# A change to a kernel

A Trainium2 kernel in Tile. Each change is traced through the code before it is run; then its result is given, and at the end why.

## The inputs

From the reference program:

~~~python
kernel_name = 'mk_cond_seq_d1_seqx_r2_3b6518'
_drawn_inputs = setup_inputs
def setup_inputs(seed: int=0):
    np.random.seed(seed)
    _w = jnp.asarray
    def _rec_inputs():
        import jax
        import jax.numpy as jnp
        _rk = jax.random.key(seed)
        x = -0.000125 + 0.9999 * jax.random.normal(jax.random.fold_in(_rk, 1), (4, 1024, 1024), jnp.float32)
        _lenS = 1024 - jax.random.randint(jax.random.fold_in(_rk, 7), (4,), 0, max(1, 1024 // 4) + 1, jnp.int32)
        _lenS2 = 1024 - jax.random.randint(jax.random.fold_in(_rk, 8), (4,), 0, max(1, 1024 // 4) + 1, jnp.int32)
        cond_2048 = 0.00782532 + 1.00527 * jax.random.normal(jax.random.fold_in(_rk, 11), (4, 1024), jnp.float32)
        return (x, cond_2048)
    x, cond_2048 = _rec_inputs()
    def _L0_cond_setup():
        import jax, jax.numpy as jnp
        import numpy as np
        B, T, LATENT, FFN, TEMB = (4, 2048, 128, 512, 1024)
        D = 8 * LATENT
        LN_EPS = 1e-05
        def _layernorm(h, g, b):
            mu = jnp.mean(h, axis=-1, keepdims=True)
            var = jnp.mean(jnp.square(h - mu), axis=-1, keepdims=True)
            return (h - mu) * jax.lax.rsqrt(var + LN_EPS) * g + b
        key = jax.random.key(seed)
        ks = jax.random.split(key, 12)
        s1 = 1.0 / np.sqrt(LATENT)
        s2 = 1.0 / np.sqrt(FFN)
        sd = 1.0 / np.sqrt(D)
        st = 1.0 / np.sqrt(TEMB)
        return {'x': jax.random.normal(ks[0], (B, T, D), dtype=jnp.float32), 'emb': jax.random.normal(ks[1], (B, TEMB), dtype=jnp.float32), 'W1': jax.random.uniform(ks[2], (8, LATENT, FFN), jnp.float32, -s1, s1), 'b1': jax.random.uniform(ks[3], (8, FFN), jnp.float32, -s1, s1), 'W2': jax.random.uniform(ks[4], (8, FFN, LATENT), jnp.float32, -s2, s2), 'b2': jax.random.uniform(ks[5], (8, LATENT), jnp.float32, -s2, s2), 'emb_W': jax.random.uniform(ks[6], (TEMB, 2 * D), jnp.float32, -st, st), 'emb_b': jax.random.uniform(ks[7], (2 * D,), jnp.float32, -st, st), 'ln_g': jnp.ones((D,), jnp.float32), 'ln_b': jnp.zeros((D,), jnp.float32), 'out_W': jax.random.uniform(ks[8], (D, D), jnp.float32, -sd, sd), 'out_b': jax.random.uniform(ks[9], (D,), jnp.float32, -sd, sd)}
    _L0_cond_all = _L0_cond_setup()
    _L0_cond_in = {k: v for k, v in _L0_cond_all.items() if k in ('W1', 'b1', 'W2', 'b2', 'emb_W', 'emb_b', 'ln_g', 'ln_b', 'out_W', 'out_b')}
    del _L0_cond_all
    return {'x': x, 'cond_2048': cond_2048, 'L0_cond_W1': _L0_cond_in['W1'], 'L0_cond_b1': _L0_cond_in['b1'], 'L0_cond_W2': _L0_cond_in['W2'], 'L0_cond_b2': _L0_cond_in['b2'], 'L0_cond_emb_W': _L0_cond_in['emb_W'], 'L0_cond_emb_b': _L0_cond_in['emb_b'], 'L0_cond_ln_g': _L0_cond_in['ln_g'], 'L0_cond_ln_b': _L0_cond_in['ln_b'], 'L0_cond_out_W': _L0_cond_in['out_W'], 'L0_cond_out_b': _L0_cond_in['out_b']}
def setup_inputs(seed=0):
    import zlib
    import numpy as np
    out = dict(_drawn_inputs(seed))
    spreads = {'L0_cond_ln_g': (1.0, 0.2), 'L0_cond_ln_b': (0.0, 0.1)}
    factors = {'L0_cond_emb_b': 6.371, 'L0_cond_out_b': 3.407}
    for name, (base, spread) in spreads.items():
        noise = np.random.default_rng([zlib.crc32(name.encode()), seed]).standard_normal(out[name].shape)
        drawn = base * np.exp(spread * noise) if base else spread * noise
        out[name] = jnp.asarray(drawn.astype(out[name].dtype))
    for name, factor in factors.items():
        out[name] = (out[name] * factor).astype(out[name].dtype)
    return out
~~~

## The kernel

This version passes the check below.

~~~python
from contextlib import ExitStack
import numpy as np
import concourse.bass as bass
import concourse.tile as tile
from concourse import mybir
from concourse._compat import with_exitstack
from concourse.masks import make_identity
F32 = mybir.dt.float32
FR = mybir.dt.float32r
AF = mybir.ActivationFunctionType
ALU = mybir.AluOpType
P = 128
T = 512
NT = 8
NE = 8
NF = 4
LAG = 3
C_B1, C_B2, C_G, C_LB, C_EB, C_OB, C_CO, C_END = 0, 32, 40, 48, 56, 72, 80, 112
@with_exitstack
def fused_kernel(ctx: ExitStack, tc: tile.TileContext, xT, w12, embw, outw, prm, out):
    nc = tc.nc
    PS = bass.MemoryType.PSUM
    wp = ctx.enter_context(tc.tile_pool(name="wp", bufs=1))
    sb = ctx.enter_context(tc.tile_pool(name="sb", bufs=2))
    p1 = ctx.enter_context(tc.tile_pool(name="p1", bufs=3, space=PS))
    p2 = ctx.enter_context(tc.tile_pool(name="p2", bufs=2, space=PS))
    po = ctx.enter_context(tc.tile_pool(name="po", bufs=2, space=PS))
    pq = ctx.enter_context(tc.tile_pool(name="pq", bufs=1, space=PS))
    par = wp.tile([P, C_END], F32, name="par")
    nc.sync.dma_start(out=par, in_=prm)
    eps = wp.tile([P, 1], F32, name="eps")
    nc.vector.memset(eps, 1e-5)
    onef = wp.tile([P, P], F32, name="onef")
    nc.vector.memset(onef, 1.0 / 1024.0)
    ones = wp.tile([P, P], FR, name="ones")
    nc.vector.tensor_copy(ones, onef)
    w1h, w1l, w2h, w2l = [], [], [], []
    owh, owl = [], []
    def split(hi, lo, src, eng_hi, eng_lo):
        if eng_hi is nc.scalar:
            nc.scalar.copy(hi, src)
        else:
            eng_hi.tensor_copy(hi, src)
        eng_lo.tensor_tensor(lo, src, hi.bitcast(F32), ALU.subtract)
    def load_w(e):
        for i, (hs, ls, nm) in enumerate(((w1h, w1l, "w1"), (w2h, w2l, "w2"))):
            raw = sb.tile([P, 512], F32, tag="hi", bufs=8, name=f"raw_{nm}_{e}")
            nc.sync.dma_start(out=raw, in_=w12[e, :, i * 512 : (i + 1) * 512])
            h = wp.tile([P, 512], FR, tag=f"{nm}h{e}", name=f"{nm}h_{e}")
            l = wp.tile([P, 512], FR, tag=f"{nm}l{e}", name=f"{nm}l_{e}")
            split(h, l, raw, nc.vector, nc.vector if e == 0 else nc.gpsimd)
            hs.append(h)
            ls.append(l)
    def load_ow(n):
        h = wp.tile([P, 1024], FR, tag="ow", bufs=16, name=f"owh_{n}")
        l = wp.tile([P, 1024], FR, tag="ow", bufs=16, name=f"owl_{n}")
        for i in range(2):
            raw = sb.tile([P, 512], F32, tag="hi", bufs=8, name=f"raw_ow_{n}_{i}")
            nc.sync.dma_start(out=raw, in_=outw[n, :, i * 512 : (i + 1) * 512])
            c = slice(i * 512, (i + 1) * 512)
            split(h[:, c], l[:, c], raw, nc.vector, nc.gpsimd)
        owh.append(h)
        owl.append(l)
    xcs = {}
    xq = {}
    def load_x(i):
        t, e = divmod(i, NE)
        xc = sb.tile([P, T], F32, tag="xc", bufs=2, name=f"xc_{i}")
        nc.sync.dma_start(out=xc, in_=xT[t, e])
        xcs[i] = xc
    def split_x(i):
        xc = xcs.pop(i)
        xh = sb.tile([P, T], FR, tag="xh", bufs=2, name=f"xh_{i}")
        xl = sb.tile([P, T], FR, tag="xl", bufs=2, name=f"xl_{i}")
        split(xh, xl, xc, nc.scalar, nc.vector)
        xq[i] = (xh, xl)
    def prefetch(i):
        if i + 2 < NT * NE:
            load_x(i + 2)
        if i + 1 < NT * NE:
            split_x(i + 1)
    sc = wp.tile([P, 8, 4], F32, name="sc")
    emb_ps = {}
    def emb_begin():
        nc.scalar.activation(sc.rearrange("p a b -> p (a b)"), par[:, C_CO:C_END], AF.Silu)
        emb_ps[0] = pq.tile([P, 512], F32, tag="q", name="emb_ps")
    def emb_step(kc):
        ps = emb_ps[0]
        ews = []
        for hf in range(2):
            ew = wp.tile([P, 1024], F32, tag="ow", bufs=16, name=f"ew_{kc}_{hf}")
            nc.sync.dma_start(out=ew, in_=embw[kc, :, hf * 1024 : (hf + 1) * 1024])
            ews.append(ew)
        for j in range(4):
            nc.tensor.matmul(
                ps[32 * j : 32 * j + 4, :],
                sc[:, kc, :],
                ews[j // 2][:, (j % 2) * 512 : (j % 2) * 512 + 512],
                start=(kc == 0),
                stop=(kc == 7),
                tile_position=(0, 32 * j),
                skip_group_check=True,
            )
    AB = wp.tile([P, 2, 8, 4], F32, name="AB")
    def emb_end():
        ident = sb.tile([P, P], F32, tag="g", name="ident")
        make_identity(nc, ident)
        eo = sb.tile([P, 512], F32, tag="g", name="eo")
        nc.vector.memset(eo, 0.0)
        ps = emb_ps.pop(0)
        for j in range(4):
            nc.vector.tensor_copy(eo[32 * j : 32 * j + 4, :], ps[32 * j : 32 * j + 4, :])
        tp = pq.tile([P, 512], F32, tag="q", name="emb_tp")
        for c in range(4):
            nc.tensor.transpose(tp[:, c * 128 : (c + 1) * 128], eo[:, c * 128 : (c + 1) * 128], ident)
        ss = sb.tile([P, 2, 8, 4], F32, tag="ss", bufs=1, name="ss")
        for k in range(2):
            for j in range(2):
                jj = 2 * k + j
                src = tp.rearrange("p (c q) -> p c q", c=4)[:, :, 32 * jj : 32 * jj + 4]
                nc.vector.tensor_tensor(
                    ss[:, k, 4 * j : 4 * j + 4, :],
                    src,
                    par[:, C_EB + 8 * k + 4 * j : C_EB + 8 * k + 4 * j + 4].unsqueeze(2).to_broadcast([P, 4, 4]),
                    ALU.add,
                )
        s1 = sb.tile([P, 8, 4], F32, tag="s1", bufs=1, name="s1")
        nc.vector.tensor_scalar(s1, ss[:, 0], 1.0, None, ALU.add)
        nc.vector.tensor_tensor(
            AB[:, 0], s1, par[:, C_G : C_G + 8].unsqueeze(2).to_broadcast([P, 8, 4]), ALU.mult
        )
        tmp = sb.tile([P, 8, 4], F32, tag="s2", bufs=1, name="tmpab")
        nc.vector.tensor_tensor(
            tmp, s1, par[:, C_LB : C_LB + 8].unsqueeze(2).to_broadcast([P, 8, 4]), ALU.mult
        )
        nc.vector.tensor_tensor(AB[:, 1], tmp, ss[:, 1], ALU.add)
    ys = {}
    accs = {}
    def ffn(t, hook):
        y = []
        ys[t] = y
        q = []
        cur = {}
        def second(e, fc, hh, hl):
            if fc == 0:
                cur["ps"] = p2.tile([P, T], F32, tag="f2", name=f"f2_{t}_{e}")
            ps = cur["ps"]
            c = slice(fc * P, (fc + 1) * P)
            nc.tensor.matmul(ps, w2h[e][:, c], hh, start=(fc == 0), stop=False)
            nc.tensor.matmul(ps, w2l[e][:, c], hh, start=False, stop=False)
            nc.tensor.matmul(ps, w2h[e][:, c], hl, start=False, stop=(fc == NF - 1))
            if fc == NF - 1:
                y.append(sb.tile([P, T], F32, tag="y", bufs=18, name=f"y_{t}_{e}"))
                nc.scalar.activation(y[e], ps, AF.Identity, bias=par[:, C_B2 + e : C_B2 + e + 1])
                if e == 1:
                    a = sb.tile([P, T], F32, tag="acc", bufs=1, name=f"acc_{t}")
                    accs[t] = a
                    nc.gpsimd.tensor_tensor(a, y[0], y[1], ALU.add)
                elif e > 1:
                    eng = nc.gpsimd if e < NE - 1 else nc.vector
                    eng.tensor_tensor(accs[t], accs[t], y[e], ALU.add)
        for e in range(NE):
            i = t * NE + e
            prefetch(i)
            xh, xl = xq.pop(i)
            for fc in range(NF):
                ps = p1.tile([P, T], F32, tag="f1", name=f"f1_{i}_{fc}")
                c = slice(fc * P, (fc + 1) * P)
                nc.tensor.matmul(ps, w1h[e][:, c], xh, start=True, stop=False)
                nc.tensor.matmul(ps, w1l[e][:, c], xh, start=False, stop=False)
                nc.tensor.matmul(ps, w1h[e][:, c], xl, start=False, stop=True)
                g = sb.tile([P, T], F32, tag="g", name=f"g_{i}_{fc}")
                nc.scalar.activation(g, ps, AF.Gelu, bias=par[:, C_B1 + e * NF + fc : C_B1 + e * NF + fc + 1])
                hh = sb.tile([P, T], FR, tag="hh", bufs=4, name=f"hh_{i}_{fc}")
                hl = sb.tile([P, T], FR, tag="hl", bufs=4, name=f"hl_{i}_{fc}")
                split(hh, hl, g, nc.scalar if fc % 4 == 3 else nc.vector, nc.vector)
                q.append((e, fc, hh, hl))
                if len(q) > LAG:
                    second(*q.pop(0))
            hook(e)
        while q:
            second(*q.pop(0))
    his = {}
    def split_s(t, d):
        s = ys[t][d]
        h = sb.tile([P, T], FR, tag="hi", bufs=8, name=f"hi_{t}_{d}")
        lo = sb.tile([P, T], FR, tag="y", bufs=18, name=f"lo_{t}_{d}")
        split(h, lo, s, nc.vector, nc.vector)
        his[(t, d)] = (h, lo)
    def stat(t, src, nm):
        sh = sb.tile([P, T], FR, tag="hh", bufs=4, name=f"sh_{nm}_{t}")
        sl = sb.tile([P, T], FR, tag="hl", bufs=4, name=f"sl_{nm}_{t}")
        split(sh, sl, src, nc.vector, nc.vector)
        ps = pq.tile([P, T], F32, tag="q", name=f"q_{nm}_{t}")
        nc.tensor.matmul(ps, ones, sh, start=True, stop=False)
        nc.tensor.matmul(ps, ones, sl, start=False, stop=True)
        return ps
    def ln_a(t):
        y = ys[t]
        mu = stat(t, accs.pop(t), "m")
        acc = sb.tile([P, T], F32, tag="acc", bufs=1, name=f"accv_{t}")
        accs[t] = acc
        for e in range(NE):
            nc.vector.tensor_tensor(y[e], y[e], mu, ALU.subtract)
            if e == 0:
                nc.scalar.activation(acc, y[e], AF.Square)
            else:
                sq = sb.tile([P, T], F32, tag="g", name=f"sq_{t}_{e}")
                nc.scalar.activation(sq, y[e], AF.Square)
                nc.vector.tensor_tensor(acc, acc, sq, ALU.add)
    def ln_b(t):
        y = ys[t]
        b = t // 2
        var = stat(t, accs.pop(t), "v")
        sd = sb.tile([P, T], F32, tag="g", name=f"sd_{t}")
        nc.scalar.activation(sd, var, AF.Sqrt, bias=eps)
        r = sb.tile([P, T], F32, tag="acc", bufs=1, name=f"r_{t}")
        nc.vector.reciprocal(r, sd)
        for e in range(NE):
            nc.vector.tensor_tensor(y[e], y[e], r, ALU.mult)
            nc.scalar.activation(
                y[e],
                y[e],
                AF.Silu,
                bias=AB[:, 1, e, b : b + 1],
                scale=AB[:, 0, e, b : b + 1],
            )
    def out_blk(t, n):
        xr = sb.tile([P, T], F32, tag="xr", bufs=3, name=f"xr_{t}_{n}")
        nc.sync.dma_start(out=xr, in_=xT[t, n])
        ps = po.tile([P, T], F32, tag="o", name=f"o_{t}_{n}")
        for d in range(NE):
            c = slice(d * P, (d + 1) * P)
            hi, lo = his[(t, d)]
            nc.tensor.matmul(ps, owh[n][:, c], hi, start=(d == 0), stop=False)
            nc.tensor.matmul(ps, owl[n][:, c], hi, start=False, stop=False)
            nc.tensor.matmul(ps, owh[n][:, c], lo, start=False, stop=(d == NE - 1))
        nc.vector.scalar_tensor_tensor(
            xr, ps, par[:, C_OB + n : C_OB + n + 1], xr, ALU.add, ALU.add
        )
        nc.sync.dma_start(out=out[t, n], in_=xr)
    load_x(0)
    load_w(0)
    load_x(1)
    split_x(0)
    emb_begin()
    def hook0(e):
        if e + 1 < NE:
            load_w(e + 1)
        emb_step(e)
    def hook1(e):
        if e == 0:
            emb_end()
            ln_a(0)
        if e == 1:
            ln_b(0)
        load_ow(e)
        if e == NE - 1:
            for d in range(NE):
                split_s(0, d)
    for t in range(NT):
        if t == 0:
            ffn(0, hook0)
            continue
        if t == 1:
            ffn(1, hook1)
        else:
            ffn(t, lambda e: split_s(t - 1, e))
        out_blk(t - 1, 0)
        ln_a(t)
        for n in (1, 2, 3):
            out_blk(t - 1, n)
        ln_b(t)
        for n in (4, 5, 6, 7):
            out_blk(t - 1, n)
    for d in range(NE):
        split_s(NT - 1, d)
    for n in range(NE):
        out_blk(NT - 1, n)
def kernel(**inputs):
    import concourse.bacc as bacc
    from concourse.bass_utils import run_bass_kernel_spmd
    a = {k: np.asarray(v) for k, v in inputs.items()}
    x = a["x"].reshape(NT, T, NE, P)
    xT = np.ascontiguousarray(x.transpose(0, 2, 3, 1))
    w1 = a["L0_cond_W1"]
    w2 = a["L0_cond_W2"].reshape(NE, NF, P, P).transpose(0, 2, 1, 3).reshape(NE, P, 512)
    w12 = np.ascontiguousarray(np.concatenate([w1, w2], axis=2))
    embw = np.ascontiguousarray(a["L0_cond_emb_W"].reshape(8, P, 2048))
    outw = np.ascontiguousarray(
        a["L0_cond_out_W"].reshape(NE, P, NE, P).transpose(2, 1, 0, 3).reshape(NE, P, 1024)
    )
    col = lambda v: np.asarray(v).reshape(-1, P).T
    prm = np.ascontiguousarray(
        np.concatenate(
            [
                col(a["L0_cond_b1"]),
                col(a["L0_cond_b2"]),
                col(a["L0_cond_ln_g"]),
                col(a["L0_cond_ln_b"]),
                col(a["L0_cond_emb_b"]),
                col(a["L0_cond_out_b"]),
                a["cond_2048"].reshape(4, 8, P).transpose(2, 1, 0).reshape(P, 32),
            ],
            axis=1,
        )
    )
    arrays = {"xT": xT, "w12": w12, "embw": embw, "outw": outw, "prm": prm}
    nc = bacc.Bacc("TRN2", target_bir_lowering=False, num_devices=1, dynamic_dma_scratch_size=512)
    args = [
        nc.dram_tensor(k, v.shape, mybir.dt.from_np(v.dtype), kind="ExternalInput").ap() for k, v in arrays.items()
    ]
    o = nc.dram_tensor("out_0_dram", (NT, NE, P, T), F32, kind="ExternalOutput").ap()
    with tile.TileContext(nc) as tc:
        fused_kernel(tc, *args, o)
    r = run_bass_kernel_spmd(nc, [arrays], core_ids=[0])
    got = np.asarray(r.results[0]["out_0_dram"])
    return np.ascontiguousarray(got.transpose(0, 3, 1, 2).reshape(4, 1024, 1024))
~~~

## The check

Each version is built for the chip and then run in the instruction-level simulator with its race detector on. The run must end, and the outputs must be finite and agree with the reference within bounds. A version can fail by a data race, a semaphore race, a deadlock, NaN or inf, wrong values, a read of memory that it has not written, or a refusal by the build. The simulator fills memory that was never written with NaN and refuses most reads of bytes that still belong to an earlier tile. Tile gives a tile its slot at its first write; tiles of one tag take their slots in the order in which the code first writes them, while other ready work may be reordered; a deadlock over slots is found when the kernel is built. The race detector takes semaphore waits and drains, with what follows from them, as order. Queue order serves between TensorE's matmuls and transposes, except in the row-tile case below; on another engine it does not order a compute instruction's write after an earlier compute instruction's read, whatever the distance. It also counts as data races, when nothing orders them, two engines on one PSUM bank and 32-partition quadrant, reads included; two matmuls from different row tiles of one tiling mode into one bank and quadrant; and two Pool instructions in which different Q7 cores both read or both write the same 16 partitions, the cores being counted from each operand's start partition. A wait on an engine's compute instruction covers its earlier compute instructions. Most reads of SBUF or PSUM bytes last written under another tensor's name are refused, padding included.

## Change 1, to the kernel above

~~~diff
--- before.py
+++ after.py
@@ -27,13 +27,15 @@
     po = ctx.enter_context(tc.tile_pool(name="po", bufs=2, space=PS))
     pq = ctx.enter_context(tc.tile_pool(name="pq", bufs=1, space=PS))
     par = wp.tile([P, C_END], F32, name="par")
-    nc.sync.dma_start(out=par, in_=prm)
     eps = wp.tile([P, 1], F32, name="eps")
     nc.vector.memset(eps, 1e-5)
     onef = wp.tile([P, P], F32, name="onef")
     nc.vector.memset(onef, 1.0 / 1024.0)
     ones = wp.tile([P, P], FR, name="ones")
     nc.vector.tensor_copy(ones, onef)
+    HH_ACT = (3,)
+    SHI_ENG = nc.vector
+    ACC_ENG = lambda e: nc.gpsimd if e < NE - 1 else nc.vector
     w1h, w1l, w2h, w2l = [], [], [], []
     owh, owl = [], []
     def split(hi, lo, src, eng_hi, eng_lo):
@@ -102,7 +104,7 @@
                 skip_group_check=True,
             )
     AB = wp.tile([P, 2, 8, 4], F32, name="AB")
-    def emb_end():
+    def emb_out():
         ident = sb.tile([P, P], F32, tag="g", name="ident")
         make_identity(nc, ident)
         eo = sb.tile([P, 512], F32, tag="g", name="eo")
@@ -110,7 +112,10 @@
         ps = emb_ps.pop(0)
         for j in range(4):
             nc.vector.tensor_copy(eo[32 * j : 32 * j + 4, :], ps[32 * j : 32 * j + 4, :])
-        tp = pq.tile([P, 512], F32, tag="q", name="emb_tp")
+        emb_ps[1] = (ident, eo)
+    def emb_tr():
+        ident, eo = emb_ps.pop(1)
+        tp = po.tile([P, 512], F32, tag="o", name="emb_tp")
         for c in range(4):
             nc.tensor.transpose(tp[:, c * 128 : (c + 1) * 128], eo[:, c * 128 : (c + 1) * 128], ident)
         ss = sb.tile([P, 2, 8, 4], F32, tag="ss", bufs=1, name="ss")
@@ -136,96 +141,88 @@
         nc.vector.tensor_tensor(AB[:, 1], tmp, ss[:, 1], ALU.add)
     ys = {}
     accs = {}
-    def ffn(t, hook):
-        y = []
-        ys[t] = y
-        q = []
-        cur = {}
-        def second(e, fc, hh, hl):
-            if fc == 0:
-                cur["ps"] = p2.tile([P, T], F32, tag="f2", name=f"f2_{t}_{e}")
-            ps = cur["ps"]
-            c = slice(fc * P, (fc + 1) * P)
-            nc.tensor.matmul(ps, w2h[e][:, c], hh, start=(fc == 0), stop=False)
-            nc.tensor.matmul(ps, w2l[e][:, c], hh, start=False, stop=False)
-            nc.tensor.matmul(ps, w2h[e][:, c], hl, start=False, stop=(fc == NF - 1))
-            if fc == NF - 1:
-                y.append(sb.tile([P, T], F32, tag="y", bufs=18, name=f"y_{t}_{e}"))
-                nc.scalar.activation(y[e], ps, AF.Identity, bias=par[:, C_B2 + e : C_B2 + e + 1])
-                if e == 1:
-                    a = sb.tile([P, T], F32, tag="acc", bufs=1, name=f"acc_{t}")
-                    accs[t] = a
-                    nc.gpsimd.tensor_tensor(a, y[0], y[1], ALU.add)
-                elif e > 1:
-                    eng = nc.gpsimd if e < NE - 1 else nc.vector
-                    eng.tensor_tensor(accs[t], accs[t], y[e], ALU.add)
-        for e in range(NE):
-            i = t * NE + e
-            prefetch(i)
-            xh, xl = xq.pop(i)
-            for fc in range(NF):
-                ps = p1.tile([P, T], F32, tag="f1", name=f"f1_{i}_{fc}")
-                c = slice(fc * P, (fc + 1) * P)
-                nc.tensor.matmul(ps, w1h[e][:, c], xh, start=True, stop=False)
-                nc.tensor.matmul(ps, w1l[e][:, c], xh, start=False, stop=False)
-                nc.tensor.matmul(ps, w1h[e][:, c], xl, start=False, stop=True)
-                g = sb.tile([P, T], F32, tag="g", name=f"g_{i}_{fc}")
-                nc.scalar.activation(g, ps, AF.Gelu, bias=par[:, C_B1 + e * NF + fc : C_B1 + e * NF + fc + 1])
-                hh = sb.tile([P, T], FR, tag="hh", bufs=4, name=f"hh_{i}_{fc}")
-                hl = sb.tile([P, T], FR, tag="hl", bufs=4, name=f"hl_{i}_{fc}")
-                split(hh, hl, g, nc.scalar if fc % 4 == 3 else nc.vector, nc.vector)
-                q.append((e, fc, hh, hl))
-                if len(q) > LAG:
-                    second(*q.pop(0))
-            hook(e)
-        while q:
-            second(*q.pop(0))
     his = {}
+    fq = {}
+    def f1(t, i):
+        e, fc = divmod(i, NF)
+        k = t * NE + e
+        if fc == 0:
+            prefetch(k)
+        xh, xl = xq[k] if fc < NF - 1 else xq.pop(k)
+        ps = p1.tile([P, T], F32, tag="f1", name=f"f1_{t}_{i}")
+        c = slice(fc * P, (fc + 1) * P)
+        nc.tensor.matmul(ps, w1h[e][:, c], xh, start=True, stop=False)
+        nc.tensor.matmul(ps, w1l[e][:, c], xh, start=False, stop=False)
+        nc.tensor.matmul(ps, w1h[e][:, c], xl, start=False, stop=True)
+        g = sb.tile([P, T], F32, tag="g", name=f"g_{t}_{i}")
+        nc.scalar.activation(g, ps, AF.Gelu, bias=par[:, C_B1 + i : C_B1 + i + 1])
+        hh = sb.tile([P, T], FR, tag="hh", bufs=4, name=f"hh_{t}_{i}")
+        hl = sb.tile([P, T], FR, tag="hl", bufs=4, name=f"hl_{t}_{i}")
+        split(hh, hl, g, nc.scalar if fc in HH_ACT else nc.vector, nc.vector)
+        fq[(t, i)] = (hh, hl)
+    f2ps = {}
+    def f2(t, i):
+        e, fc = divmod(i, NF)
+        hh, hl = fq.pop((t, i))
+        if fc == 0:
+            f2ps[t] = p2.tile([P, T], F32, tag="f2", name=f"f2_{t}_{e}")
+        ps = f2ps[t]
+        c = slice(fc * P, (fc + 1) * P)
+        nc.tensor.matmul(ps, w2h[e][:, c], hh, start=(fc == 0), stop=False)
+        nc.tensor.matmul(ps, w2l[e][:, c], hh, start=False, stop=False)
+        nc.tensor.matmul(ps, w2h[e][:, c], hl, start=False, stop=(fc == NF - 1))
+        if fc == NF - 1:
+            y = sb.tile([P, T], F32, tag="y", bufs=18, name=f"y_{t}_{e}")
+            ys[(t, e)] = y
+            nc.scalar.activation(y, ps, AF.Identity, bias=par[:, C_B2 + e : C_B2 + e + 1])
+            if e == 1:
+                accs[t] = sb.tile([P, T], F32, tag="acc", bufs=1, name=f"acc_{t}")
+                ACC_ENG(e).tensor_tensor(accs[t], ys[(t, 0)], y, ALU.add)
+            elif e > 1:
+                ACC_ENG(e).tensor_tensor(accs[t], accs[t], y, ALU.add)
     def split_s(t, d):
-        s = ys[t][d]
+        s = ys[(t, d)]
         h = sb.tile([P, T], FR, tag="hi", bufs=8, name=f"hi_{t}_{d}")
         lo = sb.tile([P, T], FR, tag="y", bufs=18, name=f"lo_{t}_{d}")
-        split(h, lo, s, nc.vector, nc.vector)
+        split(h, lo, s, nc.vector if t == 0 else SHI_ENG, nc.vector)
         his[(t, d)] = (h, lo)
-    def stat(t, src, nm):
+    def stat_split(t, nm):
+        src = accs.pop(t)
         sh = sb.tile([P, T], FR, tag="hh", bufs=4, name=f"sh_{nm}_{t}")
         sl = sb.tile([P, T], FR, tag="hl", bufs=4, name=f"sl_{nm}_{t}")
         split(sh, sl, src, nc.vector, nc.vector)
+        return sh, sl
+    def stat_mm(t, nm, hl):
         ps = pq.tile([P, T], F32, tag="q", name=f"q_{nm}_{t}")
-        nc.tensor.matmul(ps, ones, sh, start=True, stop=False)
-        nc.tensor.matmul(ps, ones, sl, start=False, stop=True)
+        nc.tensor.matmul(ps, ones, hl[0], start=True, stop=False)
+        nc.tensor.matmul(ps, ones, hl[1], start=False, stop=True)
         return ps
-    def ln_a(t):
-        y = ys[t]
-        mu = stat(t, accs.pop(t), "m")
-        acc = sb.tile([P, T], F32, tag="acc", bufs=1, name=f"accv_{t}")
-        accs[t] = acc
-        for e in range(NE):
-            nc.vector.tensor_tensor(y[e], y[e], mu, ALU.subtract)
-            if e == 0:
-                nc.scalar.activation(acc, y[e], AF.Square)
-            else:
-                sq = sb.tile([P, T], F32, tag="g", name=f"sq_{t}_{e}")
-                nc.scalar.activation(sq, y[e], AF.Square)
-                nc.vector.tensor_tensor(acc, acc, sq, ALU.add)
-    def ln_b(t):
-        y = ys[t]
-        b = t // 2
-        var = stat(t, accs.pop(t), "v")
+    def ln_center(t, mu, e):
+        y = ys[(t, e)]
+        if e == 0:
+            accs[t] = sb.tile([P, T], F32, tag="acc", bufs=1, name=f"accv_{t}")
+        acc = accs[t]
+        nc.vector.tensor_tensor(y, y, mu, ALU.subtract)
+        if e == 0:
+            nc.scalar.activation(acc, y, AF.Square)
+        else:
+            sq = sb.tile([P, T], F32, tag="g", name=f"sq_{t}_{e}")
+            nc.scalar.activation(sq, y, AF.Square)
+            nc.vector.tensor_tensor(acc, acc, sq, ALU.add)
+    def ln_rstd(t, var):
         sd = sb.tile([P, T], F32, tag="g", name=f"sd_{t}")
         nc.scalar.activation(sd, var, AF.Sqrt, bias=eps)
         r = sb.tile([P, T], F32, tag="acc", bufs=1, name=f"r_{t}")
         nc.vector.reciprocal(r, sd)
-        for e in range(NE):
-            nc.vector.tensor_tensor(y[e], y[e], r, ALU.mult)
-            nc.scalar.activation(
-                y[e],
-                y[e],
-                AF.Silu,
-                bias=AB[:, 1, e, b : b + 1],
-                scale=AB[:, 0, e, b : b + 1],
-            )
-    def out_blk(t, n):
+        return r
+    def ln_norm(t, r, e):
+        y = ys[(t, e)]
+        nc.vector.tensor_tensor(y, y, r, ALU.mult)
+    def ln_silu(t, e):
+        y = ys[(t, e)]
+        b = t // 2
+        nc.scalar.activation(y, y, AF.Silu, bias=AB[:, 1, e, b : b + 1], scale=AB[:, 0, e, b : b + 1])
+    def out_blk(t, n, cb):
         xr = sb.tile([P, T], F32, tag="xr", bufs=3, name=f"xr_{t}_{n}")
         nc.sync.dma_start(out=xr, in_=xT[t, n])
         ps = po.tile([P, T], F32, tag="o", name=f"o_{t}_{n}")
@@ -235,48 +232,90 @@
             nc.tensor.matmul(ps, owh[n][:, c], hi, start=(d == 0), stop=False)
             nc.tensor.matmul(ps, owl[n][:, c], hi, start=False, stop=False)
             nc.tensor.matmul(ps, owh[n][:, c], lo, start=False, stop=(d == NE - 1))
-        nc.vector.scalar_tensor_tensor(
-            xr, ps, par[:, C_OB + n : C_OB + n + 1], xr, ALU.add, ALU.add
-        )
-        nc.sync.dma_start(out=out[t, n], in_=xr)
+            if d == NE - 1:
+                nc.vector.scalar_tensor_tensor(
+                    xr, ps, par[:, C_OB + n : C_OB + n + 1], xr, ALU.add, ALU.add
+                )
+                nc.sync.dma_start(out=out[t, n], in_=xr)
+            cb(n, d)
     load_x(0)
     load_w(0)
+    nc.sync.dma_start(out=par, in_=prm)
     load_x(1)
     split_x(0)
     emb_begin()
-    def hook0(e):
-        if e + 1 < NE:
+    NI = NE * NF
+    for i in range(NI):
+        e, fc = divmod(i, NF)
+        if fc == 0 and e + 1 < NE:
             load_w(e + 1)
-        emb_step(e)
-    def hook1(e):
-        if e == 0:
-            emb_end()
-            ln_a(0)
-        if e == 1:
-            ln_b(0)
-        load_ow(e)
-        if e == NE - 1:
-            for d in range(NE):
-                split_s(0, d)
-    for t in range(NT):
-        if t == 0:
-            ffn(0, hook0)
-            continue
-        if t == 1:
-            ffn(1, hook1)
+        f1(0, i)
+        if i >= LAG:
+            f2(0, i - LAG)
+        if fc == 2:
+            emb_step(e)
+    st = {}
+    for i in range(NI):
+        e, fc = divmod(i, NF)
+        f1(1, i)
+        if i < LAG:
+            f2(0, NI - LAG + i)
         else:
-            ffn(t, lambda e: split_s(t - 1, e))
-        out_blk(t - 1, 0)
-        ln_a(t)
-        for n in (1, 2, 3):
-            out_blk(t - 1, n)
-        ln_b(t)
-        for n in (4, 5, 6, 7):
-            out_blk(t - 1, n)
+            f2(1, i - LAG)
+        if i == 1:
+            emb_out()
+        if i == 3:
+            st["m"] = stat_split(0, "m")
+        if i == 5:
+            emb_tr()
+            st["mu"] = stat_mm(0, "m", st["m"])
+        if fc == 0:
+            load_ow(e)
+        if 6 <= i < 14:
+            ln_center(0, st["mu"], i - 6)
+        if i == 14:
+            st["v"] = stat_split(0, "v")
+        if i == 16:
+            st["r"] = ln_rstd(0, stat_mm(0, "v", st["v"]))
+        if 20 <= i < 28:
+            ln_norm(0, st["r"], i - 20)
+    for d in range(NE):
+        ln_silu(0, d)
+        split_s(0, d)
+    for t in range(2, NT + 1):
+        st = {}
+        def cb(n, d):
+            j = n * NE + d
+            if t > NT:
+                return
+            if j in (1, 3, 5):
+                f2(t - 1, NI - LAG + j // 2)
+            if j == 5:
+                st["m"] = stat_split(t - 1, "m")
+            if j == 11:
+                st["mu"] = stat_mm(t - 1, "m", st["m"])
+                for e in range(NE):
+                    ln_center(t - 1, st["mu"], e)
+                st["v"] = stat_split(t - 1, "v")
+            if j == 32:
+                st["r"] = ln_rstd(t - 1, stat_mm(t - 1, "v", st["v"]))
+                for e in range(NE):
+                    ln_norm(t - 1, st["r"], e)
+                    ln_silu(t - 1, e)
+            if j >= 57 and j % 2 == 1 and j < 63 and t < NT:
+                f1(t, (j - 57) // 2)
+        for n in range(NE):
+            out_blk(t - 2, n, cb)
+        if t < NT:
+            for i in range(LAG, NI):
+                f1(t, i)
+                f2(t, i - LAG)
+                if i % 4 == 3:
+                    split_s(t - 1, i // 4)
     for d in range(NE):
         split_s(NT - 1, d)
     for n in range(NE):
-        out_blk(NT - 1, n)
+        out_blk(NT - 1, n, lambda n, d: None)
 def kernel(**inputs):
     import concourse.bacc as bacc
     from concourse.bass_utils import run_bass_kernel_spmd
~~~

### Trace

1. Hunks in order.
- Hunk 1: the `par` DMA leaves the top; constants `HH_ACT`, `SHI_ENG`, `ACC_ENG` are added.
- Hunks 2 and 3: `emb_end` becomes `emb_out` and `emb_tr`. `ident` and `eo` (tag "g", 2 slots) live across both, and `emb_tp` moves from pool `pq` tag "q" to pool `po` tag "o".
- Hunk 4: `ffn` becomes `f1` and `f2`. `ys` is keyed (t, e), and `stat`, `ln_a`, `ln_b` become smaller functions. Tags "f1", "f2", "g", "hh", "hl", "y" (18 slots), "acc" (1 slot) and "q" (1 slot) keep their sizes.
- Hunks 4 and 5: `out_blk` takes a callback. The driver is rewritten: LayerNorm of tile 0 is spread over the 32 trips of tile 1, and later norms sit inside the callback.

2. Moved `par` load. It is written by `nc.sync.dma_start(out=par, in_=prm)` after `load_w(0)`. The first reader is `emb_begin()`, with `par[:, C_CO:C_END]`, later in the code. `load_x`, `load_w` and `split_x` do not read `par`. The dependency is traced, so this closes.

3. Engines. `HH_ACT = (3,)` matches `fc % 4 == 3`. `ACC_ENG(e)` gives gpsimd for e = 1..6 and vector for 7, on SBUF only, so Pool touches no PSUM. `emb_tp` is one [128, 512] fp32 tile, 2 KiB, one bank. PSUM banks are 3 + 2 + 2 + 1 = 8, unchanged. SBUF tags do not grow.

4. Tag "g" over the embedding. `ident` and `eo` are written after `g_1_1`, at i = 1, and their last readers are the transposes at i = 5. With 2 slots, `g_1_2` waits for those transposes. Do the transposes need `g_1_2`? They read `ident` and `eo` and write `emb_tp` in tag "o", of which nothing earlier exists. The copies into `eo` read `emb_ps`, complete after `emb_step(7)`. `f1_1_2`, `f1_1_3` and `f1_1_4` can fill the three `p1` banks, and the transposes, being ready work with no dependency on them, may be placed ahead of the blocked `f1(1, 5)`. This stalls but does not close a cycle.

5. Tag "hh" (and "hl"), 4 slots, near i = 3. Order: `hh_1_0`, `hh_1_1`, `hh_1_2`, `hh_1_3`, `sh_m_0`, `hh_1_4`, `hh_1_5`. `f2(1, 0)` frees `hh_1_0` for `sh_m_0`. `hh_1_4` needs `hh_1_1` freed by `f2(1, 1)`, which depends on nothing of `hh_1_4`. `hh_1_5` likewise needs `f2(1, 2)`. `sh_m_0` is freed by `stat_mm` at i = 5. It closes.

6. Mean statistic timing. `f2(0, NI - LAG + i)` for i = 0, 1, 2 runs indices 29, 30, 31, so `y_0_7` and the last add into `acc_0` come at i = 2. `stat_split(0, "m")` at i = 3 pops the finished `acc_0`. `q_m_0` follows `emb_ps` in tag "q", freed by the copies in `emb_out`. Values are right here.

7. Tag "acc", one slot, in code order through tile 1.
- `acc_0`: last read by `stat_split(0, "m")`, i = 3.
- `accv_0`: first written at i = 6 in `ln_center(0, mu, 0)`, read until `stat_split(0, "v")` at i = 14.
- `acc_1`: written in `f2` when fc = 3 and e = 1, which is index 7, reached by `f2(1, i - LAG)` at i = 10.
- `r_0`: first written by `nc.vector.reciprocal(r, sd)` at i = 16.
So the order of first writes is `accv_0`, `acc_1`, `r_0`. In the passing code `ln_b(0)` ran in `hook1` at e = 1, with `second` only up to index 4, so `r_0` preceded `acc_1`. The order is now swapped.

8. Is the wait of `acc_1` satisfiable? It waits for `accv_0`, released after the split at i = 14. `sh_v_0` comes after `hh_1_14`, which needs `f2(1, 10)`. That writes `f2_1_2`, whose `p2` slot comes free when `y_1_0` is evacuated by ScalarE, without `acc_1`. The gpsimd add is merely late. This part closes.

9. Is the wait of `r_0` satisfiable? Its slot is free only when `acc_1` is released. The last access of `acc_1` is `stat_split(1, "m")`, called at t = 2, j = 5. That reads the sum after `ACC_ENG(7).tensor_tensor(accs[t], accs[t], y, ALU.add)`, which needs `y_1_7`. `y_1_7` is made by `f2(1, 31)`, also at t = 2, j = 5: the i loop of tile 1 ends at `f2(1, 28)`, so only `y_1_0` to `y_1_6` precede.

10. Does anything before `y_1_7` need `r_0`? Between the i loop and the t = 2 callback stands `for d in range(NE): ln_silu(0, d); split_s(0, d)`. `split_s` writes `lo_0_d` with `tag="y", bufs=18`. First writes of tag "y" therefore go `y_0_0`..`y_0_7`, `y_1_0`..`y_1_6`, `lo_0_0`..`lo_0_7`, `y_1_7`. `lo_0_0` reads `y_0_0` after `ln_silu(0, 0)`, which follows `ln_norm(0, st["r"], 0)`, a read of `r_0`. The cycle is:
`r_0` → release of `acc_1` → sum with `y_1_7` → first write of `y_1_7` after `lo_0_0` in tag "y" → SiLU of `y_0_0` → multiplication by `r_0`.

11. Can reordering of ready work break it? The 15 "y" tiles leave 3 free slots, so space is not the obstacle, but tiles of one tag take slots in code order, so `y_1_7` may not pass `lo_0_0`. Equally `r_0` may not pass `acc_1`. The other links are true data dependencies. No schedule removes any link.

12. Could `acc_1` and `r_0` sit in different slots? Every allocation says `tag="acc", bufs=1`, in one pool `sb`. No.

13. Later tiles, briefly. For t = 2, `accv_1` and `r_1` come at j = 11 and j = 32, while `acc_2` is first written in the i loop after `out_blk`, so the order there is acc, accv, r as before. `f1(2, 0..2)` at j = 57, 59, 61 leaves three pairs in "hh", within 4. `f2(t - 1, ...)` at j = 1, 3, 5 takes indices 29, 30, 31. At t = 8 `f1` is guarded by `t < NT`, while the final `f2` and norms still run. The fault is confined to tile 0's norm.

14. Weighing. No race, illegal operand or wrong index was found. The slot cycle of steps 7 to 12 holds on every schedule and, since a slot deadlock is found at the build, it is met before any value is computed. The forecast is a deadlock, with `r_0` waiting for `acc_1`.

Verdict before the run: it deadlocks (chance of passing: 4 in 100).

### Result

The version deadlocked.

~~~text
DeadlockException: Deadlock detected!
Tile xr_0_3_1578 (needed by I-1579, InstDMACopy from kernel.py::227) is waiting for a slot of tag 'xr' of pool 'sb' (bufs=3); all of that tag's slots are held by xr_0_0_1437, xr_0_1_1482, xr_0_2_1549.
Tile r_0_1128 (needed by I-1129, InstReciprocal from kernel.py::216) is waiting for a slot of tag 'acc' of pool 'sb' (bufs=1); all of that tag's slots are held by acc_1_986.
Tile xh_18_1802 (needed by I-1804, InstTensorCopy from kernel.py::43) is waiting for a slot of tag 'xh' of pool 'sb' (bufs=2); all of that tag's slots are held by xh_16_1327, xh_17_1728.
Tile xc_20_1865 (needed by I-1866, InstDMACopy from kernel.py::71) is waiting for a slot of tag 'xc' of pool 'sb' (bufs=2); all of that tag's slots are held by xc_18_1726, xc_19_1800.
Tile f1_2_3_1782 (needed by I-1783, InstMatmult from kernel.py::154) is waiting for a slot of tag 'f1' of pool 'p1' (bufs=3); all of that tag's slots are held by f1_2_0_1732, f1_2_1_1748, f1_2_2_1764.
If the tiles on a line above must be live at the same time, raise bufs= for their tag or give some of them another tag.
  line 353, in kernel: with tile.TileContext(nc) as tc:
~~~

## Trying a fix

Steps 9 and 10 found this cycle. `r_0_1128`, needed by I-1129 (`InstReciprocal`), waits for the one "acc" slot, held by `acc_1_986`. Tag "xr", three slots of the same size and idle through tile 1, can hold `r` without growing SBUF.

~~~diff
--- before.py
+++ after.py
@@ -213,5 +213,5 @@
         sd = sb.tile([P, T], F32, tag="g", name=f"sd_{t}")
         nc.scalar.activation(sd, var, AF.Sqrt, bias=eps)
-        r = sb.tile([P, T], F32, tag="acc", bufs=1, name=f"r_{t}")
+        r = sb.tile([P, T], F32, tag="xr", bufs=3, name=f"r_{t}")
         nc.vector.reciprocal(r, sd)
         return r
~~~

`r_0` now precedes `xr_0_0` in a tag with no earlier tile, so its wait for `acc_1` is gone. Later, `r` comes after the `xr` of block 4 and waits at most for block 2's store, which needs nothing of `r`; two slots stay for residuals. No SBUF is added. "acc" keeps the order `acc`, `accv`. The remaining risk is a fault behind the deadlock, in the rewritten schedule. Chance of passing: 90 in 100.

The patched version passed the check.

The pass confirms that `r_0` queued behind `acc_1` was the fault, and that the rewritten schedule hid no further one from the check; the patched version was not run on a chip. The patch cures the fault and keeps the whole change. It gives up some room for prefetching: while `r_1` or a later `r` is live, the residual loads of `out_blk` have two "xr" slots instead of three. No other place shows the same slip.

## Why change 1 failed

The rule that decides the case is the check's: tiles of one tag are first written in the order in which the code writes them, so a tile cannot overtake an earlier one even when its data are ready. With `bufs=1` that makes the last read of one tile a condition for the next.

In the passing kernel `ln_b(0)` ran at hook e = 1, with `second` only up to index 4, so `r_0` preceded the first accumulation tile of tile 1.

On a chip. The build stops while the instructions are being ordered, so no program exists and nothing reaches a chip.

The trace in hindsight. The forecast was right. Steps 7, 9 and 10 decided it, and their counts hold. The message names only the "acc" pair of the circle; the link through tag "y" comes from the code and the stated order rule.

Step 4 rested on scheduler freedom, "may be placed ahead of the blocked `f1(1, 5)`". The message lists no waiting "g" tile, and `f1_2_0` to `f1_2_2` hold slots, so tile 1's loop got past the transposes. The patched version leaves `ident` and `eo` in "g" and passes, which settles that doubt.

To carry over. When a change moves the first writes of tiles that share a tag, list that tag's first writes in the new code order. Where a tile finds all `bufs` slots held, follow the last uses of the holders to see whether each of them depends on the waiting tile, links through other tags' write order included. With `bufs=1` there is one holder to follow.
